# A change to a kernel

A Trainium2 kernel in raw Bass. Each change is traced through the code before it is run; then its result is given, and at the end why.

## The inputs

From the reference program:

~~~python
kernel_name = 'mk_flamingo_gated_d2_seqx_r8_b63ef2'
~~~

The reference program's inputs, by name, type and shape:

~~~text
x: float32 [8, 256, 256]
ctx_2048: float32 [8, 64, 256]
g_xattn: float32 [2]
g_ffn: float32 [2]
L0_xattn_Wq: float32 [256, 256]
L0_xattn_Wg: float32 [256, 256]
L0_xattn_bg: float32 [256]
L0_xattn_Wkv: float32 [512, 256]
L0_xattn_Wo: float32 [256, 256]
L0_ffn_router_w: float32 [8, 256]
L0_ffn_w_gate: float32 [8, 256, 176]
L0_ffn_w_up: float32 [8, 256, 176]
L0_ffn_w_down: float32 [8, 176, 256]
L0_ffn_sw_gate: float32 [256, 704]
L0_ffn_sw_up: float32 [256, 704]
L0_ffn_sw_down: float32 [704, 256]
L0_ffn_shared_gate_w: float32 [256]
L1_xattn_Wq: float32 [256, 256]
L1_xattn_bq: float32 [256]
L1_xattn_Wkv: float32 [256, 512]
L1_xattn_bkv: float32 [512]
L1_xattn_Wp: float32 [256, 256]
L1_xattn_bp: float32 [256]
L1_ffn_router_w: float32 [16, 256]
L1_ffn_gate_w: float32 [16, 176, 256]
L1_ffn_up_w: float32 [16, 176, 256]
L1_ffn_down_w: float32 [16, 256, 176]
L1_ffn_shared_gate_w: float32 [704, 256]
L1_ffn_shared_up_w: float32 [704, 256]
L1_ffn_shared_down_w: float32 [256, 704]
L1_ffn_se_gate_w: float32 [1, 256]
~~~

## The kernel

This version passes the check below. Parts that the changes do not touch are left out, as marked.

~~~python
from contextlib import ExitStack
import concourse.bass as bass
from concourse import mybir
F32 = mybir.dt.float32
F16 = mybir.dt.float16
I32 = mybir.dt.int32
U32 = mybir.dt.uint32
ACT = mybir.ActivationFunctionType
ALU = mybir.AluOpType
AX = mybir.AxisListType.X
P = 128
D = 256
# ... lines 13 to 22 left out
        self.sem, self.start = sem, start
def gated_flamingo(nc, a, out, stage=99):
    T = a["x"].shape[0]
    NT = T // P
# ... lines 27 to 39 left out
    E = (a["gu0"].shape[0], a["gu1"].shape[0])
    TOPK = (2, 4)
    NG = tuple(((T * TOPK[l] + E[l] * (P - 1)) // P + 1) // 2 for l in range(2))
# ... lines 43 to 45 left out
    with ExitStack() as ctx:
# ... lines 47 to 51 left out
        x_sb = sb("x_sb", [P, NT, D])
# ... lines 53 to 64 left out
        rw = [sb(f"rw{l}", [P, 2, C, E[l] + 1], F16) for l in range(2)]
# ... lines 66 to 80 left out
        xnf = sb("xnf", [P, NT, D])
        Kpad = xnf[:, :, :].rearrange("p t d -> p (t d)").bitcast(F16).rearrange("p (h k) -> p h k", h=HEADS)
# ... lines 83 to 89 left out
        nmr = sb("nmr", [P, NT])
# ... lines 91 to 93 left out
        mv = sb("mv", [P, NT, 2])
# ... lines 95 to 97 left out
        rstd = sb("rstd", [P, NT])
# ... lines 99 to 127 left out
        experts_ready = [sem(f"experts_ready{l}") for l in range(2)]
# ... lines 129 to 143 left out
        def at_least(eng, s, base, n):
            if isinstance(base, int) and base + n <= 0:
                return
            assert isinstance(base, int) or n > 0, "a wait on a register's value has to be positive"
            if isinstance(s, Count):
                s, n = s.sem, n + s.start
            if isinstance(base, int):
                if base + n > 0:
                    eng.wait_ge(s, base + n)
            else:
                eng.wait_ge(s, base + n)
        def meet(eng, n):
            eng.drain().then_inc(phase, 1)
            eng.wait_ge(phase, 3 * n)
        w0f, w1f, ctxf = reg32[:, 0:2560], reg32[:, 2560:4608], reg32[:, 4608:5632]
        rwf = [reg32[:, 5632:5632 + C * 9], reg32[:, 5664:5664 + C * 17]]
        def inside(base, s, lo, hi):
            return not isinstance(base, int) or lo <= base + s < hi
        def bc(ap, n):
            return ap.unsqueeze(len(ap.shape)).broadcast_to(list(ap.shape) + [n])
        kv_ps = sem("kv_ps"); kv_parts = sem("kv_parts"); kv_k = sem("kv_k"); kv_kh = sem("kv_kh")
        kv_kl = sem("kv_kl"); sum_ps = sem("sum_ps"); sum_f = sem("sum_f"); sum_hi = sem("sum_hi")
        nm_ready = sem("nm_ready")
        a_xn = sem("a_xn"); a_xT = sem("a_xT"); a_xh = sem("a_xh"); a_xl = sem("a_xl"); a_qg = sem("a_qg")
        a_act = sem("a_act"); a_phi = sem("a_phi"); a_phih = sem("a_phih"); a_phil = sem("a_phil")
        a_nd = sem("a_nd"); a_og = sem("a_og"); a_ogT = sem("a_ogT"); a_ogh = sem("a_ogh")
        a_ogl = sem("a_ogl"); a_out = sem("a_out"); a_x = sem("a_x")
        la_e, la_r, la_phi, la_att, la_og = (low32[:, i] for i in range(5))
        la_t = (low32[:, 5], low32[:, 6])
        la_z = sm[:, 0:2, :]
        la_x = [(wkh[:, 2 * u], wkh[:, 2 * u + 1]) for u in range(2)]
        la_ph, la_pl, la_oh, la_ol = (wkh[:, 4 + i] for i in range(4))
        z_eps = sb("z_eps", [P, 1])
        def stats(*tiles):
            nc.vector.drain()
            for n, t in enumerate(tiles):
                nc.vector.bn_stats(bst[:, n, :], x_sb[:, t, :])
            nc.vector.drain()
            for n, t in enumerate(tiles):
                nc.vector.bn_aggr(mv[:, t, :], bst[:, n, :])
        def stats_end(n):
            nc.vector.drain()
            nc.vector.tensor_scalar(ve[:, :], mv[:, :, 1], LN_EPS, None, ALU.add).then_inc(stats_ready, 1)
        def mm3(out_, lhs, rhs, more=False, begun=False):
            for c in range(C):
                for n, (i, j) in enumerate(HL):
                    last = nc.tensor.matmul(out_, lhs(i, c), rhs(j, c), start=(c == 0 and n == 0 and not begun),
                                            stop=(c == C - 1 and n == 2 and not more))
            return last
        KSH = SFULL + 1
        BLK = T // 512
        def both(name, *first):
            s = sem(name)
            return Count(s, 0), Count(s, first[0])
        r_xn = both("r_xn", NT // 2)
        r_xT = both("r_xT", NT // 2)
        r_xh = both("r_xh", NT // 2)
# ... lines 201 to 206 stand in the diff
        r_sel = both("r_sel", 1)
        r_count = both("r_count", 1)
        r_slots = both("r_slots", 1)
        s_gu = both("s_gu", BLK * KSH)
        s_silu = both("s_silu", BLK * KSH)
        s_h = both("s_h", BLK * KSH)
        s_hh = both("s_hh", BLK * KSH)
        s_hl = both("s_hl", BLK * KSH)
        s_d = both("s_d", BLK * KSH)
        s_accr = both("s_accr", BLK)
        e_xT = both("e_xT", NG[0])
        e_xh = both("e_xh", NG[0])
        e_xl = both("e_xl", NG[0])
        e_gu = both("e_gu", NG[0])
        e_silu = both("e_silu", NG[0])
        e_h = both("e_h", NG[0])
        e_hT = both("e_hT", NG[0])
        e_hh = both("e_hh", NG[0])
        e_hl = both("e_hl", NG[0])
        e_d = both("e_d", NG[0])
        e_y = both("e_y", NG[0])
        e_ld = list(zip(*(both(f"e_ld{u}", 16 * (NG[0] // 2)) for u in range(2))))
        e_st = list(zip(*(both(f"e_st{u}", 16 * (NG[0] // 2)) for u in range(2))))
        RING = (4, 2)
        c_ld = list(zip(*(both(f"c_ld{r}", 16 * TOPK[0] * NT // RING[0]) for r in range(RING[0]))))
        c_used = both("c_used", NT)
        scattered = both("scattered", 16 * NT * TOPK[0])
        def route_pe(pe, l):
            n = E[l] + 1
# ... lines 236 to 241 stand in the diff
                            last = nc.tensor.transpose(PS[:, j % 2, c * TB + i * P:c * TB + (i + 1) * P],
                                                       xnf[:, 2 * j + i, c * P:(c + 1) * P], idf[:, :])
                    last.then_inc(r_xT[l].sem, 1)
                if j >= 1:
                    at_least(pe, r_xl[l], 0, j)
                    at_least(pe, r_lgc[l], 0, j - 2)
                    for i in range(2):
                        t = 2 * (j - 1) + i
                        last = mm3(PS[:, 2 + (j - 1) % 2, i * n:(i + 1) * n], lambda i, c: xnT[:, i, c, t * P:(t + 1) * P],
                                   lambda j, c: rw[l][:, j, c, :])
                    last.then_inc(r_lg[l].sem, 1)
            at_least(pe, r_sel[l], 0, 1)
            cnt = PS[:, 0, 0:(NT + 1) * E[l]]
            nc.tensor.matmul(cnt, tri[:, :], selm[:, :, 0:E[l]], start=True, stop=False, skip_group_check=True)
            for t in range(NT):
                last = nc.tensor.matmul(PS[:, 0, (t + 1) * E[l]:(NT + 1) * E[l]], ones_h[:, :],
                                        selm[:, t:t + 1, 0:E[l]].broadcast_to([P, NT - t, E[l]]),
                                        start=False, stop=(t == NT - 1), skip_group_check=True)
            last.then_inc(r_count[l].sem, 1)
            meet(pe, 3 + 4 * l)
        def route_act(act, l):
            act.wait_ge(rstd_ready, 2 + 2 * l)
# ... lines 264 to 273 stand in the diff
                                         PS[:, (j - 1) % 2, :].rearrange("p (c n) -> p c n", c=C), ACT.Copy).then_inc(r_xh[l].sem, 1)
            at_least(act, r_shift[l], 0, 1)
            nc.scalar.activation(ex[:, :, 0:E[l]], ex[:, :, 0:E[l]], ACT.Exp)
            nc.scalar.activation(sm[:, 1, :], lg[:, :, E[l]], ACT.Exp, scale=-1.0).then_inc(r_exp[l].sem, 1)
            meet(act, 3 + 4 * l)
        def route_dve(dve, l):
            n, k_ = E[l], TOPK[l]
# ... lines 281 to 287 stand in the diff
                                            xnT[:, 0, :, j * TB:(j + 1) * TB], ALU.subtract).then_inc(r_xl[l].sem, 1)
                if j >= 1:
                    at_least(dve, r_lg[l], 0, j)
                    nc.vector.tensor_scalar(lg[:, 2 * j - 2:2 * j, 0:n + 1],
                                            PS[:, 2 + (j - 1) % 2, 0:2 * (n + 1)].rearrange("p (i e) -> p i e", i=2),
                                            1 / SW, None, ALU.mult).then_inc(r_lgc[l].sem, 1)
            dve.drain()
            L = lg[:, :, 0:n]
            flat = wk1[:, :, :].rearrange("p a b -> p (a b)")
            M = NT * n
            hot = flat[:, 0:k_ * M].rearrange("p (k t e) -> p k t e", k=k_, e=n)
            left = flat[:, 1024:1024 + M].rearrange("p (t e) -> p t e", e=n)
            tied = flat[:, 1536:1536 + M].rearrange("p (t e) -> p t e", e=n)
            prod = flat[:, 1024:1024 + k_ * M].rearrange("p (k t e) -> p k t e", k=k_, e=n)
            for k in range(k_):
                src = L if k == 0 else left
                nc.vector.tensor_reduce(sm[:, 0, :], src, AX, ALU.max)
                dve.drain()
                if k == 0:
                    nc.vector.tensor_tensor(ex[:, :, 0:n], L, bc(sm[:, 0, :], n), ALU.subtract).then_inc(r_shift[l].sem, 1)
                nc.vector.tensor_tensor(tied, src, bc(sm[:, 0, :], n), ALU.is_equal)
                dve.drain()
                nc.vector.tensor_tensor(tied, tied, order[:, 0:n].unsqueeze(1).broadcast_to([P, NT, n]), ALU.mult)
                dve.drain()
                nc.vector.tensor_reduce(sm[:, 8, :], tied, AX, ALU.max)
                dve.drain()
                nc.vector.tensor_tensor(hot[:, k], tied, bc(sm[:, 8, :], n), ALU.is_equal)
                dve.drain()
                nc.vector.scalar_tensor_tensor(left, hot[:, k], -3e38, src, ALU.mult, ALU.add)
                dve.drain()
            nc.vector.tensor_scalar(selm[:, 0:NT, 0:n], left, -1.5e38, None, ALU.is_lt).then_inc(r_sel[l].sem, 1)
            at_least(dve, r_exp[l], 0, 1)
            dve.drain()
            for k in range(k_):
                nc.vector.tensor_tensor(prod[:, k], hot[:, k], ex[:, :, 0:n], ALU.mult)
            dve.drain()
            nc.vector.tensor_reduce(wsel[:, 0:k_, :], prod, AX, ALU.add)
            dve.drain()
            if l == 0:
                nc.vector.tensor_tensor(sm[:, 2, :], wsel[:, 0, :], wsel[:, 1, :], ALU.add)
            else:
                nc.vector.tensor_reduce(sm[:, 2, :], ex[:, :, 0:n], AX, ALU.add)
            nc.vector.tensor_scalar(sm[:, 1, :], sm[:, 1, :], 1.0, None, ALU.add)
            dve.drain()
            nc.vector.reciprocal(sm[:, 2, :], sm[:, 2, :])
            nc.vector.reciprocal(sm[:, 1, :], sm[:, 1, :])
            dve.drain()
            for k in range(k_):
                nc.vector.scalar_tensor_tensor(wsel[:, k, :], wsel[:, k, :], tgw[:, 2 + l:3 + l], sm[:, 2, :],
# ... lines 337 to 385 left out
        def ffn_pool(pl, l):
            at_least(pl, r_slots[l], 0, 1)
            pl.wait_ge(zeroed[l], 16)
            for t in range(NT):
                for k in range(TOPK[l]):
                    nc.gpsimd.indirect_dma_start(xs[l][:, :], bass.IndirectOffsetOnAxis(ap=slotu[:, k, t:t + 1], axis=0),
                                                 xnf[:, t, :], None).then_inc(scattered[l].sem, 16)
            for u in range(2):
                at_least(pl, e_st[l][u], 0, 16 * (NG[l] // 2))
            for t in range(NT):
                r = t % RING[l]
                at_least(pl, c_used[l], 0, t + 1 - RING[l])
# ... lines 398 to 401 left out
        HALF = BLK // 2 * KSH
        def halves(half, fn):
            for s in range(half * HALF, (half + 1) * HALF + 1):
                fn(s, s < (half + 1) * HALF, s > half * HALF)
        def ffn_pe(pe, l):
# ... lines 407 to 429 left out
            pe.wait_ge(experts_ready[l], 1)
# ... lines 431 to 439 left out
            def experts(base, s):
                j = slice(2 * (base + s), 2 * (base + s) + 2) if isinstance(base, int) else bass.ds(base * 2 + 2 * s, 2)
                return nc.values_load_multi_w_load_instructions(
                    texp[0:1, j], [mybir.EngineType.PE], min_val=0, max_val=E[l] - 1,
                    skip_runtime_bounds_check_because="the table's entries are clamped to E - 1 where it is written")[1]
# ... lines 445 to 460 left out
                            last = nc.tensor.transpose(PS[0:EC, 6, (2 * n + c) * P:(2 * n + c + 1) * P],
                                                       wk1[:, 3 - u, n * EI + c * EC:n * EI + (c + 1) * EC], idf[:, :])
                    last.then_inc(e_hT[l].sem, 1)
                if inside(base, s, 2, NG[l] + 2):
                    e = experts(base, s - 2)
                    at_least(pe, e_y[l], base, s - 2)
                    for n in range(2):
                        last = mm3(PS[:, 7, n * D:(n + 1) * D],
                                   lambda i, c: wkh[0:EC, 4 + 2 * u + i, (2 * n + c) * P:(2 * n + c + 1) * P],
                                   lambda h, c: DN[l][:, bass.ds(e[n], 1), h, c, :].rearrange("p o n -> p (o n)"))
                    last.then_inc(e_d[l].sem, 1)
            transposes(0, 0)
            steps(pe, NG[l] + 2, 2, 4, 3, group)
            pe.drain().then_inc(experts_used, 1)
            at_least(pe, e_y[l], 0, NG[l])
            halves(1, shared_step)
            pe.drain().then_inc(shared_used, 1)
            meet(pe, 4 + 4 * l)
        def ffn_act(act, l):
            def shared_step(s, front, back):
                if front:
                    u, k = s % 2, s % KSH
                    r = P if k < SFULL else SREM
                    at_least(act, s_gu[l], 0, s + 1)
                    at_least(act, s_h[l], 0, s - 1)
                    nc.scalar.activation(wk1[0:r, u, :], PS[0:r, 2 * u, :], ACT.Silu, scale=1 / SW).then_inc(s_silu[l].sem, 1)
                    at_least(act, s_h[l], 0, s + 1)
                    at_least(act, s_d[l], 0, s - 1)
                    nc.scalar.activation(wkh[0:r, u, :], wk1[0:r, 2 + u, :], ACT.Copy).then_inc(s_hh[l].sem, 1)
            halves(0, shared_step)
            def high_x(base, s):
                at_least(act, e_xT[l], base, s + 1)
                nc.scalar.activation(wkh[:, 2 * (s % 2), :], PS[:, 4 + s % 2, :], ACT.Copy).then_inc(e_xh[l].sem, 1)
            def group(base, s):
                u = s % 2
                if inside(base, s, 0, NG[l] - 1):
                    high_x(base, s + 1)
                if inside(base, s, 0, NG[l]):
                    at_least(act, e_gu[l], base, s + 1)
                    at_least(act, e_h[l], base, s - 1)
                    nc.scalar.activation(wk1[:, u, 0:EG].rearrange("p (n i) -> p n i", n=2), PS[:, 2 * u:2 * u + 2, 0:EI],
                                         ACT.Silu, scale=1 / SW).then_inc(e_silu[l].sem, 1)
                if inside(base, s, 1, NG[l] + 1):
                    at_least(act, e_hT[l], base, s)
                    nc.scalar.activation(wkh[0:EC, 6 - 2 * u, :], PS[0:EC, 6, :], ACT.Copy).then_inc(e_hh[l].sem, 1)
            high_x(0, 0)
            steps(act, NG[l] + 1, 2, 4, 2, group)
            halves(1, shared_step)
            meet(act, 4 + 4 * l)
# ... lines 510 to 515 stand in the diff
                                                          ALU.mult, ALU.add)
                last.then_inc(s_accr[l].sem, 1)
            def combine(t):
                r = t % RING[l]
                at_least(dve, c_ld[l][r], 0, 16 * TOPK[l] * (t // RING[l] + 1))
                for k in range(TOPK[l]):
                    dve.drain()
                    last = nc.vector.scalar_tensor_tensor(x_sb[:, t, :], xg[:, r * TOPK[l] + k, :], wsel[:, k, t:t + 1],
                                                          x_sb[:, t, :], ALU.mult, ALU.add)
                last.then_inc(c_used[l].sem, 1)
            def shared_step(s, front, back):
                u, k, b = s % 2, s % KSH, s // KSH
                if front:
                    r = P if k < SFULL else SREM
                    at_least(dve, s_silu[l], 0, s + 1)
                    at_least(dve, s_hh[l], 0, s - 1)
                    up = PS[0:r, 2 * u + 1, :] if k < SFULL else PS[SREM:2 * SREM, 2 * u, :]
                    nc.vector.scalar_tensor_tensor(wk1[0:r, 2 + u, :], up, 1 / SW, wk1[0:r, u, :],
                                                   ALU.mult, ALU.mult).then_inc(s_h[l].sem, 1)
                    at_least(dve, s_hh[l], 0, s + 1)
                    at_least(dve, s_d[l], 0, s - 1)
                    nc.vector.tensor_tensor(wkh[0:r, 2 + u, :], wk1[0:r, 2 + u, :], wkh[0:r, u, :],
                                            ALU.subtract).then_inc(s_hl[l].sem, 1)
                if back and k == 0:
# ... lines 540 to 552 stand in the diff
                nc.vector.tensor_tensor(wkh[:, 2 * (s % 2) + 1, :], PS[:, 4 + s % 2, :], wkh[:, 2 * (s % 2), :],
                                        ALU.subtract).then_inc(e_xl[l].sem, 1)
            def group(base, s):
                u = s % 2
                if inside(base, s, 0, NG[l] - 1):
                    low_x(base, s + 1)
                if inside(base, s, 0, NG[l]):
                    at_least(dve, e_silu[l], base, s + 1)
                    nc.vector.scalar_tensor_tensor(wk1[:, 2 + u, 0:EG].rearrange("p (n i) -> p n i", n=2),
                                                   PS[:, 2 * u:2 * u + 2, EI:EG], 1 / SW,
                                                   wk1[:, u, 0:EG].rearrange("p (n i) -> p n i", n=2),
                                                   ALU.mult, ALU.mult).then_inc(e_h[l].sem, 1)
                if inside(base, s, 1, NG[l] + 1):
                    at_least(dve, e_hh[l], base, s)
                    nc.vector.tensor_tensor(wkh[0:EC, 7 - 2 * u, :], PS[0:EC, 6, :], wkh[0:EC, 6 - 2 * u, :],
                                            ALU.subtract).then_inc(e_hl[l].sem, 1)
                if inside(base, s, 2, NG[l] + 2):
                    at_least(dve, e_d[l], base, s - 1)
                    at_least(dve, e_st[l][u], base * 8, 16 * ((s - 2) // 2))
                    nc.vector.tensor_copy(xg[:, 4 + 2 * u:6 + 2 * u, :].rearrange("p n d -> p (n d)"), PS[:, 7, :])\
                        .then_inc(e_y[l].sem, 1)
# ... lines 574 to 585 stand in the diff
        q_xn = sem("q_xn"); q_xT = sem("q_xT"); q_xh = sem("q_xh"); q_xl = sem("q_xl"); q_ps = sem("q_ps")
        q_int = sem("q_int"); q_T = sem("q_T"); q_ready = sem("q_ready")
        h_qk = sem("h_qk"); h_max = sem("h_max"); h_exp = sem("h_exp"); h_int = sem("h_int"); h_pT = sem("h_pT")
        h_pc = sem("h_pc"); h_pv = sem("h_pv")
        o_norm = sem("o_norm"); o_T = sem("o_T"); o_hi = sem("o_hi"); o_lo = sem("o_lo"); o_y = sem("o_y"); o_x = sem("o_x")
        PAIRS = HEADS // 2
        NQ = NT * PAIRS
        q_row = xn32[:, 0:D]
        q_f = xn32[:, D:2 * D]
        q_t = xn32[:, 2 * D:3 * D]
        o_n = xn32[:, 3 * D:4 * D]
        q_hl = xn32[:, 4 * D:5 * D].bitcast(F16).rearrange("p (h n) -> p h n", h=2)
        o_hl = xn32[:, 5 * D:6 * D].bitcast(F16).rearrange("p (h n) -> p h n", h=2)
        q_i = xn32[:, 6 * D:7 * D].bitcast(F16)
        q_iT = [xn32[:, (7 + u) * D:(8 + u) * D].bitcast(F16).rearrange("p (g n) -> p g n", g=4) for u in range(2)]
        small = xn32[:, 9 * D:10 * D].rearrange("p (a h) -> p a h", h=HEADS)
        q_s = [small[:, 2 + u] for u in range(2)]
        q_ns = [small[:, 4 + u] for u in range(2)]
        o_sum = [small[:, 6 + u] for u in range(2)]
        h_mx = [small[:, 8 + u, 0:2] for u in range(2)]
        h_nb = [small[:, 10 + u, 0:2] for u in range(2)]
        h_e = [wk1[:, 2 * u:2 * u + 2] for u in range(2)]
        h_p = [wkh[:, 2 * u:2 * u + 2] for u in range(2)]
        h_T = [wkh[:, 4 + 2 * u:6 + 2 * u] for u in range(2)]
        def attn1_keys_pe(pe):
            for m in range(C):
                last = mm3(PS[:, 6 + m, :], lambda i, c: wa1[:, i, c, 2 * D + m * P:2 * D + (m + 1) * P],
                           lambda j, c: ctxT[:, j, c, :])
            last.then_inc(p_v, 1)
            for t in range(KT):
                mm3(PS[:, t, 0:D], lambda i, c: ctxT[:, i, c, t * P:(t + 1) * P],
                    lambda j, c: wa1[:, j, c, D:2 * D]).then_inc(p_k, 1)
            pe.wait_ge(p_vq, 1)
            for m in range(C):
                for t in range(KT):
                    last = nc.tensor.transpose(PS[:, 6 + m, :].bitcast(F16)[:, t * P:(t + 1) * P],
                                               wkh[:, m, t * P:(t + 1) * P], idh[:, :])
            last.then_inc(p_vT, 1)
            for t in range(KT):
                pe.wait_ge(p_kq, t + 1)
                if t >= 2:
                    pe.wait_ge(p_kd, t - 1)
                for g in range(4):
                    last = nc.tensor.transpose(PS[:, 4 + t % 2, :].bitcast(F16)[:, g * P:(g + 1) * P],
                                               wkh[:, 4 + t, g * P:(g + 1) * P], idh[:, :])
                last.then_inc(p_kT, 1)
        def attn1_keys_act(act):
            act.wait_ge(p_vT, 1)
            for m in range(C):
# ... lines 635 to 647 left out
        def quantise(dve, x_, y_, s_, r_, n, scale=1.0):
# ... lines 649 to 651 left out
            nc.vector.tensor_scalar(s_, s_, scale / 127.0, 1e-8, ALU.mult, ALU.max)
# ... lines 653 to 655 left out
            if scale != 1.0:
                nc.vector.tensor_scalar(r_, r_, scale, None, ALU.mult)
# ... lines 658 to 660 left out
        def attn1_keys_dve(dve):
# ... lines 662 to 677 left out
            for t in range(KT):
# ... lines 679 to 692 left out
                nc.vector.tensor_tensor(kk[:, :, 1, :], k3, kk[:, :, 0, :], ALU.subtract).then_inc(p_kq, 1)
# ... lines 694 to 798 left out
        def attn1_act(act):
# ... lines 800 to 809 left out
            def exponentials(base, s):
# ... lines 811 to 814 left out
                for h in range(2):
                    head = 2 * pair + h
                    last = nc.scalar.activation(h_e[u][:, h, :], PS[:, 2 * u + h, :], ACT.Exp, bias=h_nb[u][:, h:h + 1],
                                                scale=q_s[v][:, head:head + 1], accum_out=o_sum[v][:, head:head + 1])
# ... lines 819 to 825 left out
            def output_high(tb, ts):
                at_least(act, o_T, tb, ts + 1)
                at_least(act, o_y, tb, ts)
                for c in range(C):
                    last = nc.scalar.activation(o_hl[:, 0, c * P:(c + 1) * P], PS[:, 7, c * P:(c + 1) * P], ACT.Copy,
                                                scale=sv[:, c:c + 1])
# ... lines 832 to 849 left out
        def attn1_dve(dve):
# ... lines 851 to 853 left out
            def queries(tb, ts):
                at_least(dve, q_xT, tb, ts)
                nc.vector.tensor_scalar(q_row, row_of(tb, ts, x_sb), row_of(tb, ts, mv)[:, 0:1],
                                        row_of(tb, ts, rstd)[:, 0:1] if not isinstance(tb, int) else rstd[:, tb + ts:tb + ts + 1],
                                        ALU.subtract, ALU.mult).then_inc(q_xn, 1)
            def queries_low(tb, ts):
                at_least(dve, q_xh, tb, ts + 1)
                at_least(dve, q_ps, tb, ts)
                nc.vector.tensor_tensor(q_hl[:, 1, :], PS[:, 7, 0:D], q_hl[:, 0, :], ALU.subtract).then_inc(q_xl, 1)
# ... lines 863 to 899 left out
            def output_low(tb, ts):
                at_least(dve, o_hi, tb, ts + 1)
                at_least(dve, o_y, tb, ts)
                for c in range(C):
                    last = nc.vector.scalar_tensor_tensor(o_hl[:, 1, c * P:(c + 1) * P], PS[:, 7, c * P:(c + 1) * P],
                                                          sv[:, c:c + 1], o_hl[:, 0, c * P:(c + 1) * P],
                                                          ALU.mult, ALU.subtract)
                last.then_inc(o_lo, 1)
            def update(tb, ts):
                at_least(dve, o_y, tb, ts + 1)
                xt = row_of(tb, ts, x_sb)
# ... lines 911 to 918 left out
                nc.vector.tensor_copy(row_of(tb, ts, mv), mv1[:, :])
# ... lines 920 to 946 left out
        def _(sp):
# ... lines 948 to 951 left out
            sp.dma_start(x_sb[:, :, :], a["x"].rearrange("(t p) d -> p t d", p=P)).then_inc(ld_x, 16)
# ... lines 953 to 963 left out
            if stage >= 3:
# ... lines 965 to 972 left out
            def load_layer(l, r0):
                g = a[f"sgu{l}"].rearrange("(c p) n -> p c n", c=C)
                for n in range(4):
                    load(n, (r0, 0), g[:, n // 2:n // 2 + 1, (n % 2) * (SG // 2):(n % 2 + 1) * (SG // 2)], SG // 2)
                d = a[f"sdn{l}"][0:SFULL * P, :].rearrange("(c p) n -> p c n", p=P)
                load(0, (r0, 1), d[:, 0:2, :], 2 * D)
                load(1, (r0, 1), d[:, 2:4, :], 2 * D)
                load(2, (r0, 1), d[:, 4:5, :], D)
                load(3, (r0, 1), a[f"sdn{l}"][SFULL * P:, :].unsqueeze(1), D, SREM)
                def two_experts(base, s):
                    for k in range(2):
                        e = base * 2 + 2 * s + k if isinstance(base, int) else bass.ds(base * 2 + (2 * s + k), 1)
                        ge = a[f"gu{l}"][e] if isinstance(base, int) else a[f"gu{l}"][e, :, :].rearrange("o h n -> (o h) n")
                        de = a[f"dn{l}"][e] if isinstance(base, int) else a[f"dn{l}"][e, :, :].rearrange("o h n -> (o h) n")
                        load(2 * k, (base, r0 + 2 + s), ge.rearrange("(c p) n -> p c n", c=C), 2 * EG)
                        load(2 * k + 1, (base, r0 + 2 + s), de.rearrange("(c p) n -> p c n", c=2), 2 * D, EC)
                steps(sp, E[l] // 2, 1, 0, 0, two_experts)
            if stage >= 3:
                load_layer(0, 0)
                ffn_dma(sp, 0)
            if stage >= 6:
                load_layer(1, 2 + E[0] // 2)
                ffn_dma(sp, 1)
                for t in range(NT):
                    at_least(sp, c_used[1], 0, t + 1)
                    sp.dma_start(out.rearrange("(t p) d -> t p d", p=P)[t], x_sb[:, t, :]).then_inc(out_done, 16)
                sp.wait_ge(out_done, 16 * NT)
            else:
                sp.wait_ge(phase, 3 * {0: 1, 1: 2, 2: 3, 3: 4, 4: 6, 5: 7}[stage])
                sp.dma_start(out.rearrange("(t p) d -> p t d", p=P), x_sb[:, :, :]).then_inc(out_done, 16)
                sp.wait_ge(out_done, 16)
        def split_on_pool(pl, slot, seen, cols, hi, lo, rows=P):
            pl.wait_ge(stg_loaded[slot], seen)
            w = stg[0:rows, slot, 0:cols]
            s = swb[0:rows, 0:1].broadcast_to([rows, cols])
            nc.gpsimd.tensor_tensor(hi, w, s, ALU.mult)
            nc.gpsimd.tensor_tensor(w, w, s, ALU.mult)
            pl.drain()
            return nc.gpsimd.tensor_tensor(lo, w, hi, ALU.subtract).then_inc(stg_split[slot], 1)
        def split_layer(pl, l, r0):
            if l == 1:
                pl.wait_ge(shared_used, 1)
            for n in range(4):
                cols = slice((n % 2) * (SG // 2), (n % 2 + 1) * (SG // 2))
                split_on_pool(pl, n, 16 * (r0 + 1), SG // 2, sgu[:, 0, n // 2, cols], sgu[:, 1, n // 2, cols])
            for n in range(2):
                split_on_pool(pl, n, 16 * (r0 + 2), 2 * D, sdn[:, 0, 2 * n:2 * n + 2, :].rearrange("p c n -> p (c n)"),
                              sdn[:, 1, 2 * n:2 * n + 2, :].rearrange("p c n -> p (c n)"))
            split_on_pool(pl, 2, 16 * (r0 + 2), D, sdn[:, 0, 4, :], sdn[:, 1, 4, :])
            split_on_pool(pl, 3, 16 * (r0 + 2), D, sdn[0:SREM, 0, 5, :], sdn[0:SREM, 1, 5, :], SREM)
# ... lines 1023 to 1035 stand in the diff
            nc.gpsimd.memset(swb[:, :], SW)
            nc.gpsimd.memset(mhalf[:, :], -0.5)
            nc.gpsimd.memset(idf[:, :], 0.0)
            nc.gpsimd.memset(ones_h[:, :], 1.0)
            nc.gpsimd.memset(headmask[:, :], 1.0)
            nc.gpsimd.memset(lower[:, :, :], 1.0)
            nc.gpsimd.memset(selm[:, :, :], 0.0)
            nc.gpsimd.iota(texp[:, :], pattern=[[1, max(NS)]], base=0, channel_multiplier=0)
            pl.drain()
            nc.gpsimd.affine_select(out=idf[:, :], in_=idf[:, :], compare_op=ALU.not_equal, fill=1.0, base=0,
                                    pattern=[[-1, P]], channel_multiplier=1)
            nc.gpsimd.affine_select(out=tri[:, :], in_=ones_h[:, :], compare_op=ALU.is_gt, fill=0.0, base=0,
                                    pattern=[[1, P]], channel_multiplier=-1)
            hm = headmask[:, :].rearrange("p (b d) -> p b d", d=HD)
            nc.gpsimd.affine_select(out=hm, in_=hm, compare_op=ALU.is_ge, fill=0.0, base=0,
                                    pattern=[[-HD, P // HD], [0, HD]], channel_multiplier=1)
            nc.gpsimd.affine_select(out=lower[:, :, :], in_=lower[:, :, :], compare_op=ALU.is_gt, fill=0.0, base=0,
                                    pattern=[[1, 16], [-1, 16]], channel_multiplier=0)
            nc.gpsimd.tensor_copy(tileno[:, :], texp[:, :])
            for e in range(16):
                nc.gpsimd.memset(order[:, e:e + 1], float(16 - e))
            pl.drain()
            nc.gpsimd.affine_select(out=hm, in_=hm, compare_op=ALU.is_ge, fill=0.0, base=HD - 1,
                                    pattern=[[HD, P // HD], [0, HD]], channel_multiplier=-1)
            nc.gpsimd.tensor_copy(idh[:, :], idf[:, :])
            pl.drain().then_inc(const_ready, 1)
            for n in range(1 if stage < 2 else 2 if stage < 4 else 3 if stage < 5 else 4):
                if n == 1 and stage >= 3:
                    split_layer(pl, 0, 0)
                if n == 2:
                    ffn_pool(pl, 0)
                if n == 3 and stage >= 6:
# ... lines 1068 to 1073 stand in the diff
                ffn_pool(pl, 1)
        @block.scalar
        def _(act):
            act.wait_ge(ld_ctx, 16)
            nc.scalar.activation(ctxT[:, 0].rearrange("p c n -> p (c n)"), ctxf, ACT.Copy).then_inc(hi_done, 1)
            act.wait_ge(ld_w0, 16)
            nc.scalar.activation(wa0[:, 0].rearrange("p c n -> p (c n)"), w0f, ACT.Copy, scale=SW).then_inc(hi_done, 1)
            act.wait_ge(ld_w1, 16)
            nc.scalar.activation(wa1[:, 0].rearrange("p c n -> p (c n)"), w1f, ACT.Copy, scale=SW).then_inc(hi_done, 1)
            act.wait_ge(ld_rw, 32)
            for l in range(2):
                nc.scalar.activation(rw[l][:, 0].rearrange("p c n -> p (c n)"), rwf[l], ACT.Copy, scale=SW).then_inc(hi_done, 1)
            act.wait_ge(ld_small, 112)
            nc.scalar.activation(tg[:, :], g4[:, :], ACT.Tanh).then_inc(tg_ready, 1)
            for t in range(KT + 1):
                u = t % 2
                if t < KT:
                    act.wait_ge(kv_ps, t + 1)
                    if t >= 2:
                        act.wait_ge(sum_ps, t - 1)
                    nc.scalar.activation(wk1[:, 2 * u, 0:D], PS[:, u, 0:D], ACT.Exp, scale=1 / SW)
                    nc.scalar.activation(wk1[:, 2 * u, D:2 * D], PS[:, u, 0:D], ACT.Relu, scale=1 / SW)
                    nc.scalar.activation(wkh[:, 2 * u, 0:D], PS[:, u, D:2 * D], ACT.Copy, scale=1 / SW).then_inc(kv_parts, 1)
                    act.wait_ge(kv_k, t + 1)
                    nc.scalar.activation(wkh[:, 2 * u + 1, 0:D], wk1[:, 2 * u + 1, 0:D], ACT.Copy).then_inc(kv_kh, 1)
                for b in (2 * t - 2, 2 * t - 1) if t >= 1 else ():
                    act.wait_ge(sum_f, b + 1)
                    nc.scalar.activation(KV[:, 0, b].rearrange("p m k e -> p (m k e)"), la_t[b % 2],
                                         ACT.Copy).then_inc(sum_hi, 1)
            meet(act, 1)
            if stage >= 1:
                act.wait_ge(nm_ready, 1)
                def normalise(base, s):
                    at_least(act, a_xT, base, s - 1)
                    for i in range(2):
                        if isinstance(base, int):
                            t = 2 * (base + s) + i
                            xt, r, m = x_sb[:, t, :], rstd[:, t:t + 1], nmr[:, t:t + 1]
                        else:
                            t = bass.ds(base * 2 + (2 * s + i), 1)
                            xt, r, m = x_sb[:, t, :].rearrange("p o d -> p (o d)"), rstd[:, t], nmr[:, t]
                        last = nc.scalar.activation(xnf[:, 2 * (s % 2) + i, :], xt, ACT.Identity, bias=m, scale=r)
                    last.then_inc(a_xn, 1)
                def high_x(base, s):
                    at_least(act, a_xT, base, s + 1)
                    nc.scalar.activation(la_x[s % 2][0], PS[:, 0, :], ACT.Copy).then_inc(a_xh, 1)
                def batch(base, s):
                    if inside(base, s, 0, NB - 1):
                        high_x(base, s + 1)
                    if inside(base, s, 0, NB - 2):
                        normalise(base, s + 2)
# ... lines 1125 to 1128 left out
                    if inside(base, s, 0, NB):
                        at_least(act, a_qg, base, s + 1)
                        at_least(act, a_phi, base, s)
                        nc.scalar.activation(la_e, PS[:, 1, :], ACT.Exp, scale=1 / SW)
                        nc.scalar.activation(la_r, PS[:, 1, :], ACT.Relu, scale=1 / SW)
                        at_least(act, a_og, base, s - 1)
                        nc.scalar.activation(la_t[s % 2], PS[:, 2, :], ACT.Tanh, scale=0.5 / SW).then_inc(a_act, 1)
# ... lines 1136 to 1138 left out
                normalise(0, 0)
                normalise(0, 1)
# ... lines 1141 to 1143 left out
            if stage >= 2:
                route_act(act, 0)
            if stage >= 3:
                ffn_act(act, 0)
            if stage >= 4:
                attn1_act(act)
            if stage >= 5:
                route_act(act, 1)
            if stage >= 6:
                ffn_act(act, 1)
        @block.vector
        def _(dve):
            nc.vector.memset(z_eps[:, :], Z_EPS)
            dve.wait_ge(hi_done, 1)
            nc.vector.tensor_tensor(ctxT[:, 1].rearrange("p c n -> p (c n)"), ctxf,
                                    ctxT[:, 0].rearrange("p c n -> p (c n)"), ALU.subtract).then_inc(lo_done, 1)
            for n, (w, f) in enumerate(((wa0, w0f), (wa1, w1f), (rw[0], rwf[0]), (rw[1], rwf[1]))):
                dve.wait_ge(hi_done, n + 2)
                nc.vector.scalar_tensor_tensor(w[:, 1].rearrange("p c n -> p (c n)"), f, SW,
                                               w[:, 0].rearrange("p c n -> p (c n)"), ALU.mult, ALU.subtract)\
# ... lines 1164 to 1170 left out
            nc.vector.tensor_tensor(bgh[:, 1, :], bg[:, :], bgh[:, 0, :], ALU.subtract)
# ... lines 1172 to 1175 left out
            def keys_halves(t):
# ... lines 1177 to 1180 left out
                nc.vector.scalar_tensor_tensor(wkh[:, 2 * u, D:2 * D], PS[:, u, D:2 * D], 1 / SW, wkh[:, 2 * u, 0:D],
                                               ALU.mult, ALU.subtract)
                dve.wait_ge(kv_kh, t + 1)
                nc.vector.tensor_tensor(wkh[:, 2 * u + 1, D:2 * D], wk1[:, 2 * u + 1, 0:D], wkh[:, 2 * u + 1, 0:D],
                                        ALU.subtract).then_inc(kv_kl, 1)
            def sums(t):
                dve.wait_ge(sum_ps, t + 1)
                for b in (2 * t, 2 * t + 1):
# ... lines 1189 to 1192 left out
                    nc.vector.tensor_tensor(KV[:, 1, b].rearrange("p m k e -> p (m k e)"), la_t[b % 2],
                                            KV[:, 0, b].rearrange("p m k e -> p (m k e)"), ALU.subtract)
            for t in range(KT):
                keys_halves(t)
                dve.wait_ge(ld_x, 16)
                stats(*range(NT // KT * t, NT // KT * (t + 1)))
# ... lines 1199 to 1203 left out
            if stage >= 1:
                dve.wait_ge(rstd_ready, 1)
                nc.vector.scalar_tensor_tensor(nmr[:, :], mv[:, :, 0], -1.0, rstd[:, :], ALU.mult, ALU.mult)\
                    .then_inc(nm_ready, 1)
                def low_x(base, s):
                    at_least(dve, a_xh, base, s + 1)
                    nc.vector.tensor_tensor(la_x[s % 2][1], PS[:, 0, :], la_x[s % 2][0], ALU.subtract).then_inc(a_xl, 1)
                def batch(base, s):
# ... lines 1212 to 1226 left out
                    if inside(base, s, 2, NB + 2):
                        at_least(dve, a_ogh, base, s - 1)
                        nc.vector.tensor_tensor(la_ol, PS[:, 5, :], la_oh, ALU.subtract).then_inc(a_ogl, 1)
                    if inside(base, s, 0, NB):
# ... lines 1231 to 1235 left out
                        nc.vector.tensor_tensor(la_pl, la_phi, la_ph, ALU.subtract).then_inc(a_phil, 1)
                    if inside(base, s, 2, NB + 2):
                        at_least(dve, a_out, base, s - 1)
                        t = 2 * (s - 2)
                        xt = x_sb[:, t:t + 2, :].rearrange("p t d -> p (t d)")
                        nc.vector.scalar_tensor_tensor(xt, PS[:, 6, :], tg[:, 0:1], xt, ALU.mult, ALU.add).then_inc(a_x, 1)
                        stats(t, t + 1)
# ... lines 1243 to 1246 left out
            if stage >= 2:
                route_dve(dve, 0)
            if stage >= 3:
                ffn_dve(dve, 0)
            if stage >= 4:
                attn1_dve(dve)
            if stage >= 5:
                route_dve(dve, 1)
            if stage >= 6:
                ffn_dve(dve, 1)
        @block.tensor
        def _(pe):
# ... lines 1259 to 1286 left out
            if stage >= 1:
                def tokens(base, s):
                    at_least(pe, a_xn, base, s + 1)
                    at_least(pe, a_xl, base, s)
                    for i in range(2):
                        for c in range(C):
                            last = nc.tensor.transpose(PS[:, 0, c * TB + i * P:c * TB + (i + 1) * P],
                                                       xnf[:, 2 * (s % 2) + i, c * P:(c + 1) * P], idf[:, :])
# ... lines 1295 to 1349 left out
            if stage >= 2:
                route_pe(pe, 0)
            if stage >= 3:
                ffn_pe(pe, 0)
            if stage >= 4:
                attn1_pe(pe)
            if stage >= 5:
                route_pe(pe, 1)
            if stage >= 6:
# ... lines 1359 to 1399 left out
~~~

## The check

Each version is built for the chip and then run in the instruction-level simulator with its race detector on. The run must end, and the outputs must be finite and agree with the reference within bounds. A version can fail by a data race, a semaphore race, a deadlock, NaN or inf, wrong values, a read of memory that it has not written, or a refusal by the build. The simulator fills memory that was never written with NaN and refuses most reads of bytes that still belong to an earlier tile.

## Change 1, to the kernel above

~~~diff
--- before.py
+++ after.py
@@ -201,6 +201,7 @@
         r_xl = both("r_xl", NT // 2)
         r_lg = both("r_lg", NT // 2)
         r_lgc = both("r_lgc", NT // 2)
+        r_xd = both("r_xd", NT // 2)
         r_nm = both("r_nm", 1)
         r_shift = both("r_shift", 1)
         r_exp = both("r_exp", 1)
@@ -236,6 +237,7 @@
             for j in range(NT // 2 + 1):
                 if j < NT // 2:
                     at_least(pe, r_xn[l], 0, j + 1)
+                    at_least(pe, r_xd[l], 0, j + 1)
                     at_least(pe, r_xl[l], 0, j - 1)
                     for c in range(C):
                         for i in range(2):
@@ -264,10 +266,9 @@
             at_least(act, r_nm[l], 0, 1)
             for j in range(NT // 2 + 1):
                 if j < NT // 2:
-                    for t in (2 * j, 2 * j + 1):
-                        last = nc.scalar.activation(xnf[:, t, :], x_sb[:, t, :], ACT.Identity, bias=nmr[:, t:t + 1],
-                                                    scale=rstd[:, t:t + 1])
-                    last.then_inc(r_xn[l].sem, 1)
+                    t = 2 * j
+                    nc.scalar.activation(xnf[:, t, :], x_sb[:, t, :], ACT.Identity, bias=nmr[:, t:t + 1],
+                                         scale=rstd[:, t:t + 1]).then_inc(r_xn[l].sem, 1)
                 if j >= 1:
                     at_least(act, r_xT[l], 0, j)
                     nc.scalar.activation(xnT[:, 0, :, (j - 1) * TB:j * TB],
@@ -281,7 +282,13 @@
             dve.wait_ge(rstd_ready, 2 + 2 * l)
             nc.vector.scalar_tensor_tensor(nmr[:, :], mv[:, :, 0], -1.0, rstd[:, :], ALU.mult, ALU.mult)\
                 .then_inc(r_nm[l].sem, 1)
+            def normalise(t):
+                nc.vector.tensor_scalar(xnf[:, t, :], x_sb[:, t, :], mv[:, t, 0:1], rstd[:, t:t + 1],
+                                        ALU.subtract, ALU.mult).then_inc(r_xd[l].sem, 1)
+            normalise(1)
             for j in range(NT // 2 + 1):
+                if j + 1 < NT // 2:
+                    normalise(2 * j + 3)
                 if j < NT // 2:
                     at_least(dve, r_xh[l], 0, j + 1)
                     nc.vector.tensor_tensor(xnT[:, 1, :, j * TB:(j + 1) * TB], PS[:, j % 2, :].rearrange("p (c n) -> p c n", c=C),
@@ -510,6 +517,7 @@
         def ffn_dve(dve, l):
             def shared_out(b):
                 at_least(dve, s_d[l], 0, (b + 1) * KSH)
+                dve.drain()
                 for i in range(4):
                     t = 4 * b + i
                     last = nc.vector.scalar_tensor_tensor(x_sb[:, t, :], PS[:, 4 + i, 0:D], sgate[:, t:t + 1], x_sb[:, t, :],
@@ -540,13 +548,11 @@
                     shared_out(b - 1)
                 if front and s > HALF:
                     i = s - HALF - 1
-                    if l == 0:
-                        for t in range(2 * i, min(2 * i + 2, NT)):
-                            combine(t)
-                        if i in (2, 4, 6):
-                            stats(*range(2 * i - 4, 2 * i))
-                    else:
-                        combine(i)
+                    before, now = (min(NT, 8 * j // 5) if l == 0 else max(0, j - 1) for j in (max(i - 1, 0), i))
+                    for t in range(before, now):
+                        combine(t)
+                        if l == 0 and t % 4 == 3 and t < NT - 4:
+                            stats(*range(t - 3, t + 1))
             halves(0, shared_step)
             def low_x(base, s):
                 at_least(dve, e_xh[l], base, s + 1)
@@ -574,12 +580,11 @@
             low_x(0, 0)
             steps(dve, NG[l] + 2, 2, 4, 3, group)
             halves(1, shared_step)
+            for t in range(NT if l == 0 else HALF - 3, NT):
+                combine(t)
             if l == 0:
                 stats(*range(NT - 4, NT))
                 stats_end(2)
-            else:
-                for t in range(HALF - 1, NT):
-                    combine(t)
             meet(dve, 4 + 4 * l)
         p_v = sem("p_v"); p_vq = sem("p_vq"); p_vT = sem("p_vT"); p_vd = sem("p_vd"); p_k = sem("p_k")
         p_kq = sem("p_kq"); p_kT = sem("p_kT"); p_kd = sem("p_kd"); p_zero = sem("p_zero")
@@ -1023,13 +1028,16 @@
             pl.drain().then_inc(shared_ready[l], 1)
             if l == 1:
                 pl.wait_ge(experts_used, 1)
-            for e in range(E[l]):
+            split_experts(pl, l, r0, 0, E[l] - 2 if l == 0 else E[l])
+        def split_experts(pl, l, r0, first, end):
+            for e in range(first, end):
                 k, seen = e % 2, 16 * (r0 + 3 + e // 2)
                 split_on_pool(pl, 2 * k, seen, 2 * EG, GU[l][:, e, 0].rearrange("p c n -> p (c n)"),
                               GU[l][:, e, 1].rearrange("p c n -> p (c n)"))
                 split_on_pool(pl, 2 * k + 1, seen, 2 * D, DN[l][:, e, 0].rearrange("p c n -> p (c n)"),
                               DN[l][:, e, 1].rearrange("p c n -> p (c n)"), EC)
-            pl.drain().then_inc(experts_ready[l], 1)
+            if end == E[l]:
+                pl.drain().then_inc(experts_ready[l], 1)
         @block.gpsimd
         def _(pl):
             nc.gpsimd.memset(zero[:, :], 0.0).then_inc(const_ready, 1)
@@ -1068,6 +1076,8 @@
                     split_layer(pl, 1, 2 + E[0] // 2)
                 pl.wait_ge(stats_ready, n + 1)
                 nc.gpsimd.tensor_tensor(rstd[:, :], ve[:, :], mhalf[:, :], ALU.pow).then_inc(rstd_ready, 1)
+                if n == 1 and stage >= 3:
+                    split_experts(pl, 0, 0, E[0] - 2, E[0])
             if stage == 3:
                 ffn_pool(pl, 0)
             if stage >= 6:
~~~

### Trace

1. The hunks, in order.
 - New pair `r_xd = both("r_xd", NT // 2)`, one more semaphore.
 - `route_pe`: extra wait `at_least(pe, r_xd[l], 0, j + 1)` before the transposes into `PS[:, j % 2]`.
 - `route_act`: ScalarE normalises only tile 2j into `xnf`.
 - `route_dve`: VectorE normalises odd tiles from `x_sb`, `mv`, `rstd`.
 - `shared_out`: `dve.drain()` added.
 - `shared_step`: new spacing of `combine(t)` and `stats`.
 - Tail of `ffn_dve`: new range of combines.
 - `split_layer`: expert loop moved to `split_experts`; layer 0 leaves two experts out; `experts_ready` only when `end == E[l]`.
 - Pool main loop: the last two experts of layer 0 are split after the n = 1 `rstd`.

2. Sizes. `rwf` has widths 9 and 17, so E = (8, 16). The removed code combined tiles 2i, 2i+1 and took stats at i = 2, 4, 6, then `NT - 4` to NT. That covers every tile once only with NT = 16. T = 2048 and BLK = 4. `sdn` has five full chunks and one remainder, so KSH = 6 and HALF = 12. `sb` tiles default to F32, as `xnf` bitcast to F16 suggests.

3. Are all odd tiles written, once? `normalise(1)` runs before the loop. At j = 0 tile 3, j = 3 tile 9, j = 6 tile 15; at j = 7 the test `8 < 8` is false. That gives tiles 1, 3, ..., 15 and eight increments. Layer 1 starts from Count 8, equal to `NT // 2`. PE's last wait in layer 0 is 8. ScalarE writes 0, 2, ..., 14 and still gives eight `r_xn` increments. The coverage is complete.

4. Can the new wait close a cycle? PE at j = 0 needs `r_xd` 1, given before any wait of the loop. At j = 1 it needs 2, given by `normalise(3)` before VectorE waits `r_xh` 1. At j = 2 it needs 3: VectorE first passes `r_xh` 1 and issues the low half of pair 0, then `normalise(5)`. `r_xh` 1 needs `r_xT` 1, which needs only `r_xd` 1. At VectorE j = 1 the wait `r_lg` 1 needs PE's j = 1 transposes (`r_xd` 2, already given) and `r_xl` 1, given. At j = 7, PE needs `r_xd` 8, issued at VectorE j = 6 before its `r_xh` 7 wait; that needs only `r_xd` 7. VectorE always leads by one pair, so no cycle forms.

5. Who else holds `xnf` when VectorE writes tile 1? In layer 0, PE transposed `xnf[:, 0:4]` during gated attention. The stage table puts phase 3*2 after that attention, so a meet of three engines with `eng.drain().then_inc(phase, 1)` stands between. The attention's own end lines are left out, but SP's stage-1 wait of `3 * 2` fixes the count. In layer 1, `Kpad` aliases `xnf`; the table gives phase 6 after attention 1. VectorE is itself a party to both meets, so its write is no less ordered than ScalarE's was.
 The scatter of layer 0 also reads `xnf`. Those DMAs are far earlier than layer-1 routing, and attention 1 already has to overwrite the same bytes.

6. Inputs and legality of the new instruction. `mv` and `rstd` are F32 `[P, 1]` pointer scalars, one dtype as the Trainium skill's VectorE page asks of two pointer scalars. The same subtract/multiply shape appears in `queries`. Everything starts at partition 0. `rstd` comes after `dve.wait_ge(rstd_ready, 2 + 2 * l)`; `mv` is read by the `nmr` instruction just ahead, and `stats_end` drained before Pool could produce `rstd`. The next `mv` writer is `stats` in the FFN, on VectorE after many drains. The next `rstd` writer waits `stats_ready`, incremented by VectorE later. Both scalars are stable.

7. Does the scatter see the odd tiles? PE waits all `r_xd`, later increments `r_count`; VectorE drains repeatedly before `r_slots`, and Pool waits `r_slots`. Even tiles are ordered through `r_xn` and PE. Both kinds are ordered before `indirect_dma_start` reads `xnf[:, t, :]`.

8. Combine schedule, layer 0. s runs 13 to 23, so i runs 0 to 10. `8*j//5` for j = 0..10 is 0, 1, 3, 4, 6, 8, 9, 11, 12, 14, 16. Thus i = 0 does nothing, i = 1 tile 0, i = 5 tiles 6 and 7, i = 10 tiles 14 and 15. All 16 are done; the tail range is `range(16, 16)`.
 Layer 1: `max(0, j - 1)` gives nothing at i = 0 and 1, tile 0 at i = 2, tile 8 at i = 10. The tail `range(9, 16)` does the rest. No tile is missed or doubled.

9. Are stats taken on final rows? t = 3 at i = 3 reads tiles 0 to 3; t = 7 at i = 5 reads 4 to 7; both blocks had `shared_out` in the first half. t = 11 is at i = 8, s = 21; `shared_out(2)` for tiles 8 to 11 ran at s = 18. Tiles 12 to 15 are taken after `halves(1)`, which contains `shared_out(3)` at s = 24. `stats` drains before reading and between `bn_stats` and `bn_aggr`; reuse of `bst` is behind the next opening drain.

10. Could a shared addition race a combine on one row? At s = 23 `combine(15)` writes `x_sb[:, 15]`, and at s = 24 `shared_out(3)` reads and writes it. The Trainium skill's VectorE page warns that same-engine read-after-write is not safe by issue order alone; the added `dve.drain()` stands between. In the other direction, every combine drains before each addition. This closes in both orders.

11. Layer 1 output. SP stores tile t at `c_used[1]` t + 1. Tile 8 is combined at s = 23, after `shared_out(2)` at s = 18. Tiles 12 to 15 are combined after `shared_out(3)`. The combine is therefore each row's last write, and its own completion raises the semaphore.

12. Gather ring. Pool waits `c_used` t + 1 - RING; combines still go in rising t, so `c_ld` values 32, 64, ... in layer 0 cannot be met by the wrong tile. Combine waits depend on expert stores, which wait for nothing in the second half. Delaying tiles adds no new semaphore wait to that half or to a gather.

13. Pool split. Layer 0 first does experts 0 to 5, no increment; the later call does 6 and 7 with `seen = 16 * 6 = 96`, then drains and increments `experts_ready[0]`. Layer 1's call has end 16 and increments once. Both calls follow the definition of `split_experts` in the builder. SP's loads of experts 6 and 7 need slots freed by 4 and 5, already split. Pool's `stats_ready` 2 comes from attention 0, which waits no expert; then the split runs ahead of `ffn_pool(0)`. PE waits for `experts_ready` before using the weights. No cycle.

14. Does the later write to `GU[0]`, `DN[0]` of experts 6 and 7 meet another user? Previously these bytes were written before routing and had to survive it to the experts, so routing cannot write them; earlier users were already safe from an earlier write. The staging slots do live longer, now into routing. Their allocation is left out, so an alias there cannot be tested; the printed lines name no routing buffer through `stg`. Layer 1 loads into a slot still follow `stg_split` in unchanged order.

15. Weighing. Counts, ranges and waits all agree, and one extra semaphore is the only resource growth. The riskiest new access is `shared_out(3)` updating rows just combined, closed by its `dve.drain()`; next is VectorE's write into `xnf`, closed by the meets and `r_xd`. The remaining doubt is an unseen alias of the staging area. The forecast is that the version passes.

Verdict before the run: it passes the check (chance of passing: 88 in 100).

### Result

The version passed the check.

## Why change 1 passed

A near version failed with a data race:

~~~text
RaceCondition: Single-core race (core 0)
READ(sb_x_sb) without proper synchronization with prior op WRITE(sb_x_sb) which is DVE instruction #438, but this READ is only synchronized with DVE instructions through #437.
Prior Instruction I-3267 : DVE TensorScalarPtr out=[dt.float32@sb_x_sb_set+3840:[[4096, 128], [1, 256]]] in=[dt.float32@sb_wa0_set+1792:[[2560, 128], [1, 256]], dt.float32@sb_wsel_set+31:[[64, 128], [1, 1]], dt.float32@sb_x_sb_set+3840:[[4096, 128], [1, 256]]] op0=AluOpType.mult reverse0=False op1=AluOpType.add reverse1=False apply_transpose=False is_tensor_scalar_addr=False is_scalar_tensor_tensor=True is_tensor_tensor_scan=False negate_second_output=False  update:S[c_used]++1
[cut]
~~~

From that version to this one:

~~~diff
--- before.py
+++ after.py
@@ -518,4 +518,5 @@
             def shared_out(b):
                 at_least(dve, s_d[l], 0, (b + 1) * KSH)
+                dve.drain()
                 for i in range(4):
                     t = 4 * b + i
@@ -580,5 +581,5 @@
             steps(dve, NG[l] + 2, 2, 4, 3, group)
             halves(1, shared_step)
-            for t in range(NT if l == 0 else HALF - 2, NT):
+            for t in range(NT if l == 0 else HALF - 3, NT):
                 combine(t)
             if l == 0:
~~~

In layer 0 the new spacing makes `combine` take tiles 14 and 15 at s = 23 (`8 * j // 5` goes from 14 to 16). At s = 24, `shared_out(3)` updates tiles 12 to 15 of the same `x_sb`. The drains inside `combine` come before each addition, so none follows the last one, k = 1 of tile 15. The added `dve.drain()` in `shared_out` closes that gap.

The near version lacks it. Its message names a prior write at `sb_x_sb_set+3840` = 15 * 256, with `wsel` offset 31 = 16 + 15: `combine(15)`, k = 1, with `S[c_used]++1`. The later read was synchronised only through #437. The reader is cut off; likely it is tile 15's addition in `shared_out(3)`, since `stats` opens with its own drain.

The message gives the rule that decides: a read must be synchronised with the earlier write, even on one engine. The Trainium skill's VectorE page agrees that the engine's own DRAIN does not make such a read safe. It also says that one intervening DVE op removed the measured staleness, and three additions (tiles 12 to 14) precede this read, so chip harm is unclear.

The near version's `HALF - 2` is 10, which skips layer 1's tile 9. `c_used[1]` would stop at 15 while SP waits for 16, likely a hang (not run). `HALF - 3` = 9 closes this.

The trace in hindsight. The forecast was right. Step 10 decided it: it named tile 15 at s = 23 against `shared_out(3)` at s = 24, and the drain between, the pair the near run's message points to. Step 8's `range(9, 16)` closes the near version's other difference.

Step 4 is false twice: "which needs only `r_xd` 1" (`r_xT` 1 also needs `r_xn` 1) and "that needs only `r_xd` 7" (`r_xh` 7 also needs `r_xn` 7 and PE's `r_xl` 5). ScalarE and earlier VectorE trips give these, so no cycle follows.

Steps 5, 7, 12, 13 and 14 lean in part on left-out lines (attention, the slot computation, expert stores, `load`, the staging allocation). The pass settles the staging alias doubt for the simulator only.

To carry over. When read-modify-write updates of the same rows are moved closer together on VectorE, check for a wait that covers the last write of one, or a drain, between that write and the first read of the other, and recount the tail range so that each tile is handled once.
